# A change to a kernel

A Trainium2 kernel in raw Bass. Each change is traced through the code before it is run; then its result is given, and at the end why.

## The inputs

From the reference program:

~~~python
kernel_name = 'mk_flamingo_gated_d1_seqx_r8_5731e6'
~~~

The reference program's inputs, by name, type and shape:

~~~text
x: float32 [8, 256, 256]
ctx_2048: float32 [8, 64, 256]
itok_Sx4_0_63: int32 [256, 4]
g_xattn: float32 [1]
g_ffn: float32 [1]
L0_xattn_desc_router: float32 [64, 256]
L0_xattn_W_q: float32 [256, 256]
L0_xattn_b_q: float32 [256]
L0_ffn_gate_w: float32 [256, 8]
L0_ffn_gate_b: float32 [8]
L0_ffn_fc1_w: float32 [8, 256, 1024]
L0_ffn_fc1_b: float32 [8, 1024]
L0_ffn_fc2_w: float32 [8, 1024, 256]
L0_ffn_fc2_b: float32 [8, 256]
L0_ffn_alpha: float32 [8]
~~~

## The kernel

This version passes the check below. Parts that the changes do not touch are left out, as marked.

~~~python
from contextlib import ExitStack
import concourse.bass as bass
from concourse import mybir
ALU = mybir.AluOpType
ACT = mybir.ActivationFunctionType
AX = mybir.AxisListType
F32 = mybir.dt.float32
F16 = mybir.dt.float16
I32 = mybir.dt.int32
U32 = mybir.dt.uint32
P = 128
X_SCALE = 16.0
W_SCALE = 128.0
C_SCALE = 16.0
H_SCALE = 16.0
MASKED = -1.0e30
EPS = 1e-5
class Count:
    def __init__(self):
        self.n = 0
    def up(self, by=1):
        self.n += by
        return self.n
def flamingo_block(nc, x, ctx_sets, token_sets, g_xattn, g_ffn, desc, w_q, b_q, gate_w, gate_b,
                   fc1_w, fc1_b, fc2_w, fc2_b, alpha, out):
    B, S, D = x.shape
    NS = ctx_sets.shape[1]
    KSET = token_sets.shape[1]
    E, _, F = fc1_w.shape
    T = B * S
    NT = T // P
    GT = 4
    NG = NT // GT
    KC = D // P
    FC = F // P
    HALVES = S // P
    CAP = T + P
    TILES = (2 * T - E) // P + E
    SPARE = TILES - 2 * T // P
    W_COMB = D
    W_TOK = W_COMB + E
    ROW = W_TOK + 1
    NU = 2 * E
    NSTAGE = 4
    NX = 4
    HEAD = 8
    UNROLL = 4
    LOOPS = (TILES - HEAD) // UNROLL
# ... lines 49 to 51 left out
    xsort = nc.dram_tensor("xsort", [E * CAP + SPARE * P, ROW], I32, kind="Internal").ap()
    with ExitStack() as stack:
        def sb(name, shape, dt=F32):
            return stack.enter_context(nc.sbuf_tensor(name, shape, dt))
        def sem(name):
            return stack.enter_context(nc.semaphore(name))
# ... lines 58 to 62 left out
        stage_buf = [wstage[:, 0, :], wstage[:, 1, :],
                     w1hi[:, E - 2:E].rearrange("p e k f -> p (e k f)").bitcast(F32),
                     w2hi[:, E - 2:E].rearrange("p e f d -> p (e f d)").bitcast(F32)]
        arena = sb("arena", [P, NT, D])
        xs = arena
        xn = sb("xn", [P, GT, D])
        xn1 = w2lo[:, E - 1].rearrange("p f d -> p (f d)").bitcast(F32).rearrange("p (t d) -> p t d", t=GT)
        xnT = sb("xnT", [P, 2, 2, KC, P])
        rows = sb("rows", [P, 2, GT, ROW], I32)
        early = rows[:, :, :, :].rearrange("p g t w -> p (g t w)").bitcast(F32)
        wq_sb = early[:, 0:2 * D].rearrange("p (c d) -> p c d", c=KC)
        bq_bc = early[:, 2 * D:3 * D].rearrange("p (c q) -> p c q", c=KC)
        desc_sb = early[0:NS, 3 * D:4 * D]
        bias_rows = early[0:E * FC + KC, 4 * D:4 * D + P]
        ctx_buf = sb("ctx_buf", [P, B, D])
        ctx_hi = w1lo[:, E - 2].rearrange("p k f -> p (k f)")
        ctx_lo = w1lo[0:NS, E - 1].rearrange("p k f -> p (k f)")
        descT = sb("descT", [P, KC, NS])
        proj = sb("proj", [P, KC, NS])
# ... lines 82 to 87 left out
        gw_sb = sb("gw_sb", [P, KC, E])
        gb_bc = sb("gb_bc", [P, E])
        alpha_bc = sb("alpha_bc", [P, E])
        Q = P // 4
# ... lines 92 to 99 left out
        before = sb("before", [P, P])
# ... lines 101 to 161 left out
        tr_i = sb("tr_i", [1, TILES], I32)
# ... lines 163 to 174 left out
        bank = [stack.enter_context(nc.psum_tensor(f"bank{i}", [P, 512], F32)) for i in range(8)]
        x_in = [sem(f"x_in{g}") for g in range(NG)]
        small_in = sem("small_in")
        small2_in = sem("small2_in")
        ctx_in = sem("ctx_in")
        ctx_hi_ready = sem("ctx_hi_ready")
        ctx_ready = sem("ctx_ready")
        b2_zero = sem("b2_zero")
        b2_hi_ready = sem("b2_hi_ready")
        b2_ready = sem("b2_ready")
        comb_split_ready = sem("comb_split_ready")
        w_in = [sem(f"w_in{s}") for s in range(NSTAGE)]
        w_hi = sem("w_hi")
        w_lo = sem("w_lo")
        pool_const = sem("pool_const")
        pool_step = sem("pool_step")
        vec_const = sem("vec_const")
        vec_step = sem("vec_step")
        gates_ready = sem("gates_ready")
        descT_ps = sem("descT_ps")
        descT_sb = sem("descT_sb")
# ... lines 196 to 203 left out
        xn1_done = sem("xn1_done")
        tr1_ps = sem("tr1_ps")
        pair_used = sem("pair_used")
        tr_pairs = sem("tr_pairs")
# ... lines 208 to 211 left out
        wT_ps = sem("wT_ps")
        wT_sb = sem("wT_sb")
        attn_ps = sem("attn_ps")
        x1_ready = sem("x1_ready")
        ln2 = sem("ln2")
        xn2_done = sem("xn2_done")
        tr2_ps = sem("tr2_ps")
        hi_ready = sem("hi_ready")
        row_ready = sem("row_ready")
        logits_read = sem("logits_read")
        gdiff_ready = sem("gdiff_ready")
        gexp_ready = sem("gexp_ready")
        comb_ready = sem("comb_ready")
        picks_ready = sem("picks_ready")
        rank_ps = sem("rank_ps")
        rank_read = sem("rank_read")
        slots_ready = sem("slots_ready")
        combT_ps = sem("combT_ps")
        combT_sb = sem("combT_sb")
# ... lines 231 to 234 left out
        scattered = [sem(f"scattered{r}") for r in range(2)]
# ... lines 236 to 256 left out
        xn2_of = [xn] * (NG - 1) + [xn1]
        def unit_parts(u):
            e = u // 2
            if u % 2 == 0:
                return w1hi[:, e].rearrange("p k f -> p (k f)"), w1lo[:, e].rearrange("p k f -> p (k f)")
            return w2hi[:, e].rearrange("p k f -> p (k f)"), w2lo[:, e].rearrange("p k f -> p (k f)")
        STEPS = NG + 3
        UNITS = [1, 1, 1, 2, 2, 1, 2]
        LATE = [1, 1, 1, 1, 1, 1, 0, 0]
        unit_at = [sum(UNITS[:s]) for s in range(STEPS + 1)]
        late_at = [unit_at[-1] + sum(LATE[:i]) for i in range(HEAD + 1)]
        assert late_at[-1] == NU and all(late_at[i] >= min(2 * (i + 1), NU) for i in range(HEAD))
        stage_of = [u % NSTAGE if u < NU - 4 else u % 2 for u in range(NU)]
        before_in = [max([w for w in range(u) if stage_of[w] == stage_of[u]], default=None) for u in range(NU)]
        nth_in = [stage_of[:u + 1].count(stage_of[u]) for u in range(NU)]
        pair_at = {(1, 0): 0}
        for s in range(STEPS):
            if 0 <= s - 2 < NG:
                pair_at[(2, s - 2)] = 2 * len(pair_at)
            if s + 1 < NG:
                pair_at[(1, s + 1)] = 2 * len(pair_at)
        block = stack.enter_context(nc.Block())
        @block.sync
        def _(sp):
            def load_unit(u):
                e, s = u // 2, stage_of[u]
                if before_in[u] is not None:
                    sp.wait_ge(w_hi, before_in[u] + 1)
                    sp.wait_ge(w_lo, before_in[u] + 1)
                if u % 2 == 0:
                    src = fc1_w[e].rearrange("(k p) f -> p k f", p=P)
                    dst = stage_buf[s].rearrange("p (k f) -> p k f", k=KC)
                else:
                    src = fc2_w[e].rearrange("(k p) d -> p k d", p=P)
                    dst = stage_buf[s].rearrange("p (k d) -> p k d", k=FC)
                sp.dma_start(dst, src).then_inc(w_in[s], 16)
            def load_tokens(g):
                sp.dma_start(xs[:, g * GT:(g + 1) * GT, :], xt[:, g * GT:(g + 1) * GT, :]).then_inc(x_in[g], 16)
            load_tokens(0)
            for dst, src in (
# ... lines 297 to 304 left out
            ):
                sp.dma_start(dst, src).then_inc(small2_in, 16)
            load_tokens(1)
            for h in range(2):
                sp.dma_start(ctx_buf[h * NS:(h + 1) * NS, :, :], ctx_sets.rearrange("b n d -> n b d")).then_inc(ctx_in, 16)
            load_tokens(2)
            load_tokens(3)
            sp.wait_ge(small_in, 16 * NSMALL)
            sp.wait_ge(small2_in, 16 * NSMALL2)
            for u in range(NSTAGE):
                load_unit(u)
            sp.wait_ge(pool_const, 3)
            for k in range(SPARE):
                sp.dma_start(xsort[E * CAP + k * P:E * CAP + (k + 1) * P, :], pad_row[:, :]).then_inc(spare_out, 16)
            sp.dma_start(out[T:T + P, :], pad_row[:, 0:D].bitcast(F32)).then_inc(pad_out_init, 16)
            for u in range(NSTAGE, unit_at[-1]):
                load_unit(u)
            sp.wait_ge(pads_ready, 1)
            for e in range(E):
                at = sp.value_load(pad_at[0:1, e:e + 1], min_val=e * CAP, max_val=e * CAP + T)
                sp.dma_start(xsort[bass.ds(at, P), :], pad_row[:, :]).then_inc(pads_out, 16)
            def load_tile(i, s):
                row = sp.value_load(tr_i[0:1, bass.ds(i, 1)], min_val=0, max_val=E * CAP + (SPARE - 1) * P)
                sp.dma_start(xg[:, s, :], xsort[bass.ds(row, P), :]).then_inc(xg_in[s], 16)
            sp.wait_ge(table_ready, 1)
            for r in range(2):
                sp.wait_ge(scattered[r], 16 * 4 * GT)
            sp.wait_ge(spare_out, 16 * SPARE)
            sp.wait_ge(pads_out, 16 * E)
            for i in range(NX):
                load_tile(i, i)
            u = unit_at[-1]
            while before_in[u] < unit_at[-1]:
                load_unit(u)
                u += 1
            for i in range(NX, HEAD):
                sp.wait_ge(cur_ready, i - NX + 1)
                load_tile(i, i % NX)
                while u < NU and before_in[u] < late_at[i - NX + 1]:
                    load_unit(u)
                    u += 1
            assert u == NU
            with sp.Fori(HEAD // NX, TILES // NX) as m:
                for s in range(NX):
                    sp.wait_ge(cur_ready, m * NX + (s + 1 - NX))
                    load_tile(m * NX + s, s)
            for i in range(TILES // NX * NX, TILES):
                sp.wait_ge(cur_ready, i - NX + 1)
                load_tile(i, i % NX)
        @block.tensor
        def _(pe):
            pe.wait_ge(small_in, 16 * NSMALL)
            pe.wait_ge(pool_const, 1)
            for c in range(KC):
                mm = pe.transpose(bank[2][:, c * NS:(c + 1) * NS], desc_sb[:, c * P:(c + 1) * P], ident[0:NS, 0:NS])
            mm.then_inc(descT_ps, 1)
            nb = E * FC + KC
            pe.transpose(bank[4][:, 0:nb], bias_rows[:, :], ident[0:nb, 0:nb]).then_inc(b1T_ps, 1)
            pe.wait_ge(descT_sb, 1)
            for k in range(KC):
                for c in range(KC):
                    mm = pe.matmul(bank[3][:, k * NS:(k + 1) * NS], wq_sb[:, c, k * P:(k + 1) * P], descT[:, c, :],
                                   start=(c == 0), stop=(c == KC - 1))
            mm.then_inc(proj_ps, 1)
            pe.wait_ge(bq_ready, 1)
            for c in range(KC):
                mm = pe.matmul(bank[4][:, 2 * NS:3 * NS], bq_bc[:, c, :], descT[:, c, :],
                               start=(c == 0), stop=(c == KC - 1))
            mm.then_inc(bias_ps, 1)
            def transposed_pairs(ln, g, rows_in, done_sem, ps_sem, rhs, n, put):
                base = pair_at[(ln, g)]
                def products(j):
                    pe.wait_ge(tr_pairs, base + j + 1)
                    for t in range(2):
                        q = 2 * j + t
                        for k in range(KC):
                            mm = pe.matmul(put[:, q * n:(q + 1) * n], xnT[:, (base + j) % 2, t, k, :], rhs[:, k, :],
                                           start=(k == 0), stop=(k == KC - 1))
                    mm.then_inc(pair_used, 1)
                for j in range(2):
                    pe.wait_ge(done_sem, g * GT + 2 * j + 2)
                    if base + j >= 2:
                        pe.wait_ge(tr_pairs, base + j - 1)
                    for t in range(2):
                        for k in range(KC):
                            mm = pe.transpose(bank[(base + j) % 2][:, (t * KC + k) * P:(t * KC + k + 1) * P],
                                              rows_in[:, 2 * j + t, k * P:(k + 1) * P], ident[:, :])
                    mm.then_inc(ps_sem, 1)
                if ln == 1 and g == 0:
                    pe.wait_ge(proj_ready, 1)
                if ln == 2 and g >= 1:
                    pe.wait_ge(rank_read, g)
                products(0)
                products(1)
            def scores(g):
                if g >= 2:
                    pe.wait_ge(scores_read, g - 1)
                transposed_pairs(1, g, xn1, xn1_done, tr1_ps, proj, NS, bank[2 + g % 2])
            def attention(g):
                pe.wait_ge(wset_ready, g + 1)
                if g == 0:
                    pe.wait_ge(bias_read, HALVES)
                if g >= 3:
                    pe.wait_ge(combT_sb, g - 2)
                tb = bank[4][:, 0:GT * P // 2].bitcast(F16)
                for t in range(GT):
                    mm = pe.transpose(tb[:, t * P:(t + 1) * P], wsum[:, t, :, :].rearrange("p a n -> p (a n)"), ident16[:, :])
                mm.then_inc(wT_ps, 1)
                pe.wait_ge(wT_sb, g + 1)
                if g == 0:
                    pe.wait_ge(ctx_ready, 1)
                for j in range(2):
                    if g == 1:
                        pe.wait_ge(x1_ready, j + 1)
                    if g == 2:
                        pe.wait_ge(x1_ready, 2 + j + 1)
                    if g >= 3:
                        pe.wait_ge(init_ready, 2 * (g - 3) + j + 1)
                    for t in range(2):
                        q = 2 * j + t
                        put = bank[5 + j][:, t * D:(t + 1) * D]
                        b = (g * GT + q) // HALVES
                        pe.matmul(put, wT[:, q, :], ctx_hi[:, b * D:(b + 1) * D], start=True, stop=False)
                        mm = pe.matmul(put, wT[0:NS, q, :], ctx_lo[:, b * D:(b + 1) * D], start=False, stop=True)
                    mm.then_inc(attn_ps, 1)
            def logits(g):
                if g == 0:
                    pe.wait_ge(small2_in, 16 * NSMALL2)
                transposed_pairs(2, g, xn2_of[g], xn2_done, tr2_ps, gw_sb, E, bank[7])
            def ranks(g):
                pe.wait_ge(picks_ready, g + 1)
                if g == NG - 1:
                    pe.matmul(bank[7][:, GT * E:(GT + 1) * E], ones[:, :], earlier[:, NT, :],
                              start=True, stop=True).then_inc(count_ps, 1)
                tiles = slice(g * GT, (g + 1) * GT)
                pe.matmul(bank[7][:, 0:GT * E], before[:, :], picks[:, tiles, :].rearrange("p t e -> p (t e)"),
                          start=True, stop=False)
                pe.matmul(bank[7][:, 0:GT * E], ones[:, :], earlier[:, tiles, :].rearrange("p t e -> p (t e)"),
                          start=False, stop=True).then_inc(rank_ps, 1)
            def bias2(g):
                pe.wait_ge(comb_split_ready, g + 1)
                if g == 0:
                    pe.wait_ge(b2_ready, 1)
                pe.wait_ge(wT_sb, min(g + 3, NG))
                for t in range(GT):
                    mm = pe.transpose(bank[4][0:3 * Q, 0:GT * P // 2].bitcast(F16)[:, t * P:(t + 1) * P],
                                      comb_split[:, g % 2, t, :, :].rearrange("p a e -> p (a e)"), ident16[:, :])
                mm.then_inc(combT_ps, 1)
                pe.wait_ge(combT_sb, g + 1)
                for j in range(2):
                    pe.wait_ge(x1_ready, 2 * min(g + 2, NG - 1) + j + 1)
                    if g + 2 >= NG:
                        pe.wait_ge(init_ready, 2 * (g - 1) + j + 1)
                    for t in range(2):
                        mm = pe.matmul(bank[5 + j][:, t * D:(t + 1) * D], combT[:, 2 * j + t, :], b2_split[:, :],
                                       start=True, stop=True)
                    mm.then_inc(b2_ps, 1)
            scores(0)
            for s in range(STEPS):
                if 0 <= s - 1 < NG:
                    attention(s - 1)
                if 0 <= s - 2 < NG - 1:
                    logits(s - 2)
                if s + 1 < NG:
                    scores(s + 1)
                if s == NG + 1:
                    ranks(NG - 1)
                if 0 <= s - 3 < NG:
                    bias2(s - 3)
                if 0 <= s - 2 < NG - 1:
                    ranks(s - 2)
                if s == NG:
                    logits(NG - 1)
            def transpose_tile(i, s):
                pe.wait_ge(xg_in[s % NX], i // NX * 16 + 16 if isinstance(i, int) else (i - s % NX) * (16 // NX) + 16)
                if not (isinstance(i, int) and i < 2):
                    pe.wait_ge(xT_sb, i - 1)
                part = xg[:, s % NX, 0:D].bitcast(F16)
                tb = bank[6 + s % 2][:, 0:D].bitcast(F16)
                for q in range(2 * KC):
                    mm = pe.transpose(tb[:, q * P:(q + 1) * P], part[:, q * P:(q + 1) * P], ident16[:, :])
                mm.then_inc(xT_ps, 1)
            def fc1_operands(c, e):
                return [[w[:, bass.ds(e, 1), k, c * P:(c + 1) * P].rearrange("p a f -> p (a f)")
                         for w in (w1hi, w1lo)] for k in range(KC)]
            def fc2_operands(c, e):
                return [w[:, bass.ds(e, 1), c, :].rearrange("p a d -> p (a d)") for w in (w2hi, w2lo)]
            def fc1(i, s, c, ws):
# ... lines 493 to 503 left out
                if c % (FC // 2) == FC // 2 - 1:
                    mm.then_inc(fc1_ps, 1)
            def fc2(i, s, c, ws):
                yb = bank[4 + s % 2][:, 0:D]
                if c == 0 and not (isinstance(i, int) and i < 2):
                    pe.wait_ge(y_ready, i - 1)
                if c % (FC // 2) == 0:
                    pe.wait_ge(lo_done, i * 2 + (c // (FC // 2) + 1))
                hp = hhi[s % 2][:, c * P:(c + 1) * P]
                lp = hlo[s % 2][:, c * P:(c + 1) * P]
                for n, (h, w) in enumerate(((hp, ws[0]), (hp, ws[1]), (lp, ws[0]))):
                    mm = pe.matmul(yb, h, w, start=(c == 0 and n == 0), stop=(c == FC - 1 and n == 2))
                if c == FC - 1:
                    mm.then_inc(y_ps, 1)
            def experts(i, n):
                return nc.values_load_multi_w_load_instructions(
                    te_i[0:1, bass.ds(i, n)], engines=[mybir.EngineType.PE], min_val=0, max_val=E - 1,
                    skip_runtime_bounds_check_because="table() keeps the experts within 0 .. E - 1")[1]
# ... lines 522 to 557 left out
        def _(act):
# ... lines 559 to 566 left out
            def normalise(g, dst, rstd, shift, done_sem):
                for t in range(GT):
                    n = g * GT + t
                    act.activation(dst[:, t, :], xs[:, n, :], ACT.Identity, bias=shift[:, n:n + 1],
                                   scale=rstd[:, n:n + 1]).then_inc(done_sem, 1)
            def copy_pairs(ln, g, ps_sem, pairs=(0, 1)):
                for j in pairs:
                    u = pair_at[(ln, g)] + j
                    act.wait_ge(ps_sem, 2 * g + j + 1)
                    if u >= 2:
                        act.wait_ge(pair_used, u - 1)
                    act.activation(xnT[:, u % 2, :, :, :].rearrange("p t k q -> p (t k q)"), bank[u % 2][:, :],
                                   ACT.Copy).then_inc(tr_pairs, 1)
            def norm1(g):
                act.wait_ge(ln1, g + 1)
                if g >= 1:
                    act.wait_ge(tr1_ps, 2 * g)
                normalise(g, xn1, rstd1, shift1, xn1_done)
            def norm2(g):
                act.wait_ge(ln2, g + 1)
                if g == NG - 1:
                    act.wait_ge(tr1_ps, 2 * NG)
                elif g >= 1:
                    act.wait_ge(tr2_ps, 2 * g)
                    act.wait_ge(row_ready, g)
                normalise(g, xn2_of[g], rstd2, shift2, xn2_done)
            def rows_hi(g):
                act.wait_ge(xn2_done, (g + 1) * GT)
                if g >= 2:
                    act.wait_ge(scattered[g % 2], 16 * 2 * GT)
                act.activation(rows[:, g % 2, :, 0:P].bitcast(F16), xn2_of[g][:, :, :], ACT.Copy).then_inc(hi_ready, 1)
            def weights_hi(u):
                act.wait_ge(w_in[stage_of[u]], 16 * nth_in[u])
                if u == NU - 4:
                    act.wait_ge(w_lo, u)
                act.activation(unit_parts(u)[0], stage_buf[stage_of[u]], ACT.Copy, scale=W_SCALE).then_inc(w_hi, 1)
            def route_exp(g):
                act.wait_ge(gdiff_ready, g + 1)
                act.activation(gediff[:, g % 2, :], gdiff[:, g % 2, :], ACT.Exp).then_inc(gexp_ready, 1)
            def store_rows(g):
                act.wait_ge(init_ready, 2 * (g + 1))
                act.dma_start(out_t[:, g * GT:(g + 1) * GT, :], xs[:, g * GT:(g + 1) * GT, :]).then_inc(out_init, 16)
# ... lines 609 to 612 left out
            for s in range(STEPS):
# ... lines 614 to 630 left out
                if 0 <= s - 2 < NG - 1:
                    norm2(s - 2)
                    copy_pairs(2, s - 2, tr2_ps)
                if s + 1 < NG:
                    norm1(s + 1)
                if 0 <= s - 2 < NG:
                    rows_hi(s - 2)
                if s + 1 < NG:
                    copy_pairs(1, s + 1, tr1_ps, pairs=(0,))
                if 0 <= s - 2 < NG - 1:
                    route_exp(s - 2)
                if s + 1 < NG:
                    copy_pairs(1, s + 1, tr1_ps, pairs=(1,))
                if s == NG + 1:
                    route_exp(NG - 1)
                if 0 <= s - 3 < NG:
                    act.wait_ge(combT_ps, s - 2)
                    act.activation(combT[:, :, :].rearrange("e t p -> e (t p)"),
                                   bank[4][0:3 * Q, 0:GT * P // 2].bitcast(F16), ACT.Copy).then_inc(combT_sb, 1)
                if s == NG:
                    norm2(NG - 1)
                units = list(range(unit_at[s], unit_at[s + 1]))
                for u in units[:1]:
                    weights_hi(u)
                if s == NG:
                    copy_pairs(2, NG - 1, tr2_ps)
                for u in units[1:]:
                    weights_hi(u)
                if 0 <= s - 4 < NG:
                    store_rows(s - 4)
            store_rows(NG - 1)
            act.activation(tg_gelu[:, :], gcol[:, :], ACT.Gelu)
            def gelu(i, s, half):
                if half == 0:
                    act.wait_ge(b1_ready, i + 1)
                act.wait_ge(fc1_ps, i * 2 + (half + 1))
                if not (isinstance(i, int) and i < 2):
                    act.wait_ge(lo_done, i * 2 + (half - 3))
                for c in range(FC // 2):
                    f = half * (FC // 2) + c
                    op = act.activation(h32[s % 2][:, f * P:(f + 1) * P],
                                        bank[2 * (s % 2) + half][:, c * P:(c + 1) * P], ACT.Gelu,
                                        bias=b1cur[:, s % NX, f:f + 1], scale=1.0 / (X_SCALE * W_SCALE))
                op.then_inc(gelu_done, 1)
            def weigh(i, s):
                act.wait_ge(cur_ready, i + 1)
                act.wait_ge(y_ps, i + 1)
                if not (isinstance(i, int) and i < 2):
                    act.wait_ge(added, i * 16 - 16)
                act.activation(y_sb[:, s % 2, :], bank[4 + s % 2][:, 0:D], ACT.Copy,
                               scale=wcur[:, s % NX:s % NX + 1]).then_inc(y_ready, 1)
            act.wait_ge(out_init, 16 * NG)
            def tile(i, s, first=False):
                gelu(i, s, 0)
                if not first:
                    weigh(i - 2, s + NX - 2)
                gelu(i, s, 1)
# ... lines 688 to 699 left out
        def _(v):
            done = Count()
            def row_stats(g, tiles, mv, stats_done):
                for t in tiles:
                    v.bn_stats(stats[:, g * GT + t, :], xs[:, g * GT + t, :]).then_inc(vec_step, 1)
                v.wait_ge(vec_step, done.up(len(tiles)))
                for t in tiles:
                    v.bn_aggr(mv[:, g * GT + t, :], stats[:, g * GT + t, :]).then_inc(stats_done, 1)
            def norm1_stats(g):
                v.wait_ge(x_in[g], 16)
                row_stats(g, range(GT), mv1, stats1)
# ... lines 711 to 805 left out
            def route(g):
                v.wait_ge(pair_used, pair_at[(2, g)] + 2)
                v.scalar_tensor_tensor(out=logit[:, :, :], in0=bank[7][:, 0:GT * E].rearrange("p (t e) -> p t e", t=GT),
                                       scalar=1.0 / X_SCALE, in1=gb_bc[:, :].unsqueeze(1).to_broadcast([P, GT, E]),
                                       op0=ALU.mult, op1=ALU.add).then_inc(vec_step, 1)
                v.wait_ge(vec_step, done.up())
                for t in range(GT):
                    v.max(gtop[:, g % 2, t, :], logit[:, t, :]).then_inc(vec_step, 1)
                v.wait_ge(vec_step, done.up(GT))
                v.tensor_tensor(gdiff[:, g % 2, :], gtop[:, g % 2, :, 1], gtop[:, g % 2, :, 0], ALU.subtract).then_inc(gdiff_ready, 1)
                for t in range(GT):
                    v.max_index(gtopi[:, g % 2, t, :], gtop[:, g % 2, t, :], logit[:, t, :]).then_inc(vec_step, 1)
                v.wait_ge(vec_step, done.up(GT))
                v.tensor_copy(gtop2f[:, :, :], gtopi[:, g % 2, :, 0:2]).then_inc(vec_step, 1)
                v.wait_ge(vec_step, done.up())
                v.tensor_tensor(onehot[:, :, :, :].rearrange("p t k e -> p (t k) e"),
                                iota64[:, 0:E].unsqueeze(1).to_broadcast([P, GT * 2, E]),
                                gtop2f[:, :, :].rearrange("p t k -> p (t k)").unsqueeze(2).to_broadcast([P, GT * 2, E]),
                                ALU.is_equal).then_inc(vec_step, 1)
                v.wait_ge(vec_step, done.up())
                tiles = slice(g * GT, (g + 1) * GT)
                v.tensor_tensor(picks[:, tiles, :], onehot[:, :, 0, :], onehot[:, :, 1, :], ALU.add).then_inc(vec_step, 1)
                v.wait_ge(vec_step, done.up())
                e2, gate = gediff[:, g % 2, :], tg[:, 1:2]
                def add_picks(t):
                    n = g * GT + t
                    v.tensor_tensor(earlier[:, n + 1, :], earlier[:, n, :], picks[:, n, :], ALU.add).then_inc(
                        picks_ready if t == GT - 1 else vec_step, 1)
                add_picks(0)
                v.wait_ge(gexp_ready, g + 1)
                v.tensor_scalar(gden[:, :], e2, 1.0, None, ALU.add).then_inc(vec_step, 1)
                v.wait_ge(vec_step, done.up(2))
                add_picks(1)
                v.reciprocal(gden[:, :], gden[:, :]).then_inc(vec_step, 1)
                v.wait_ge(vec_step, done.up(2))
                add_picks(2)
                v.tensor_scalar(gpair[:, :, 0], gden[:, :], gate, None, ALU.mult).then_inc(vec_step, 1)
                v.scalar_tensor_tensor(out=gpair[:, :, 1], in0=gden[:, :], scalar=gate, in1=e2,
                                       op0=ALU.mult, op1=ALU.mult).then_inc(vec_step, 1)
                v.wait_ge(vec_step, done.up(3))
                add_picks(3)
                v.tensor_tensor(oh_tmp[:, :, :, :].rearrange("p t k e -> p (t k) e"),
                                onehot[:, :, :, :].rearrange("p t k e -> p (t k) e"),
                                gpair[:, :, :].rearrange("p t k -> p (t k)").unsqueeze(2).to_broadcast([P, GT * 2, E]),
                                ALU.mult).then_inc(vec_step, 1)
                v.wait_ge(vec_step, done.up())
                v.wait_ge(picks_ready, g + 1)
                v.tensor_tensor(comb[:, g % 2, :, :], oh_tmp[:, :, 0, :], oh_tmp[:, :, 1, :], ALU.add).then_inc(vec_step, 1)
                v.wait_ge(vec_step, done.up())
                v.tensor_tensor(comb[:, g % 2, :, :], comb[:, g % 2, :, :],
                                alpha_bc[:, :].unsqueeze(1).to_broadcast([P, GT, E]), ALU.mult).then_inc(comb_ready, 1)
                v.wait_ge(comb_ready, g + 1)
                if g >= 2:
                    v.wait_ge(combT_ps, g - 1)
                parts = comb_split[:, g % 2, :, :, :]
                v.tensor_copy(parts[:, :, 0:2, 0:E],
                              comb[:, g % 2, :, :].unsqueeze(2).to_broadcast([P, GT, 2, E])).then_inc(vec_step, 1)
                v.wait_ge(vec_step, done.up())
                v.tensor_tensor(parts[:, :, 2, 0:E], comb[:, g % 2, :, :], parts[:, :, 0, 0:E],
                                ALU.subtract).then_inc(comb_split_ready, 1)
            def slots(g):
                v.wait_ge(rank_ps, g + 1)
# ... lines 868 to 875 left out
                if g >= 2:
                    v.wait_ge(scattered[g % 2], 16 * 2 * GT)
                v.tensor_scalar(rows[:, g % 2, :, W_COMB:W_TOK].bitcast(F32), comb[:, g % 2, :, :],
                                1.0 / (H_SCALE * W_SCALE), None, ALU.mult)
                v.tensor_copy(slot_i[:, g, :, :], slot_f[:, :, :]).then_inc(slots_ready, 1)
            def start_output(g):
                for j in range(2):
                    v.wait_ge(b2_ps, 2 * g + j + 1)
                    v.wait_ge(xn2_done, (g + 1) * GT)
                    pair = xs[:, g * GT + 2 * j:g * GT + 2 * j + 2, :].rearrange("p t d -> p (t d)")
                    v.scalar_tensor_tensor(out=pair, in0=bank[5 + j][:, :], scalar=1.0 / W_SCALE, in1=pair,
                                           op0=ALU.mult, op1=ALU.add).then_inc(init_ready, 1)
            def weights_lo(u):
                v.wait_ge(w_hi, u + 1)
                if u == NU - 1:
                    v.wait_ge(row_ready, NG)
                hi, lo = unit_parts(u)
                v.scalar_tensor_tensor(out=lo, in0=stage_buf[stage_of[u]], scalar=W_SCALE, in1=hi,
                                       op0=ALU.mult, op1=ALU.subtract).then_inc(w_lo, 1)
            def split_constants():
                v.wait_ge(ctx_hi_ready, 1)
                v.scalar_tensor_tensor(out=ctx_lo, in0=ctx_buf[0:NS, :, :].rearrange("p b d -> p (b d)"), scalar=C_SCALE,
                                       in1=ctx_hi[0:NS, :], op0=ALU.mult, op1=ALU.subtract).then_inc(ctx_ready, 1)
                v.wait_ge(b2_hi_ready, 1)
                r = slice(Q, Q + E)
                v.scalar_tensor_tensor(out=b2_split[r, :], in0=b2_sb[r, :], scalar=W_SCALE, in1=b2_split[r, :],
                                       op0=ALU.mult, op1=ALU.subtract).then_inc(b2_ready, 1)
            def table():
                v.wait_ge(count_ps, 1)
                v.tensor_tensor(cnt[:, :], bank[7][:, GT * E:(GT + 1) * E], region[:, :], ALU.subtract).then_inc(vec_step, 1)
                v.tensor_copy(pad_at[:, :], bank[7][0:1, GT * E:(GT + 1) * E]).then_inc(pads_ready, 1)
                v.wait_ge(vec_step, done.up())
                v.tensor_scalar(cnt_i[:, :], cnt[:, :], float(P - 1), None, ALU.add).then_inc(vec_step, 1)
                v.wait_ge(vec_step, done.up())
                v.tensor_single_scalar(tl_i[:, :], cnt_i[:, :], 7, op=ALU.logical_shift_right).then_inc(vec_step, 1)
                v.wait_ge(vec_step, done.up())
                v.tensor_scalar(tl[:, :], tl_i[:, :], 1.0, None, ALU.max).then_inc(vec_step, 1)
                v.wait_ge(vec_step, done.up())
                v.tensor_tensor_scan(ctl[:, :], ones[:, 0:E], tl[:, :], 0.0, ALU.mult, ALU.add).then_inc(vec_step, 1)
                v.wait_ge(vec_step, done.up())
                v.tensor_tensor(over[:, :, :], ctl[0:1, :].unsqueeze(1).to_broadcast([1, TILES, E]),
                                iota_t[:, :].unsqueeze(2).to_broadcast([1, TILES, E]), ALU.is_le).then_inc(vec_step, 1)
                v.wait_ge(vec_step, done.up())
                v.tensor_tensor(over2[:, :, :], over[:, :, :], tl[0:1, :].unsqueeze(1).to_broadcast([1, TILES, E]),
# ... lines 920 to 922 left out
                v.tensor_reduce(tc_f[:, :], over2[:, :, :], AX.X, ALU.add).then_inc(vec_step, 1)
                v.tensor_scalar(te_i[:, :], te_f[:, :], float(E - 1), None, ALU.min).then_inc(vec_step, 1)
                v.wait_ge(vec_step, done.up(2))
                v.tensor_tensor(tc_f[:, :], iota_t[:, :], tc_f[:, :], ALU.subtract).then_inc(vec_step, 1)
                v.wait_ge(vec_step, done.up())
                v.tensor_scalar(tc_f[:, :], tc_f[:, :], float(P), None, ALU.mult).then_inc(vec_step, 1)
                v.wait_ge(vec_step, done.up())
                v.scalar_tensor_tensor(out=tr_i[:, :], in0=te_f[:, :], scalar=float(CAP), in1=tc_f[:, :],
                                       op0=ALU.mult, op1=ALU.add).then_inc(table_ready, 1)
            norm1_stats(1)
            for s in range(STEPS):
# ... lines 934 to 936 left out
                if s == 0:
                    split_constants()
                if 0 <= s - 1 < NG:
                    add_attention(s - 1)
                if s + 2 < NG:
                    norm1_stats(s + 2)
                units = list(range(unit_at[max(s - 1, 0)], unit_at[s]))
                for u in units[:1]:
                    weights_lo(u)
                if 0 <= s - 2 < NG:
                    route(s - 2)
                if 0 <= s - 3 < NG and s < NG + 1:
                    start_output(s - 3)
                if 0 <= s - 2 < NG:
                    slots(s - 2)
                if s == NG + 1:
                    table()
                for u in units[1:] + (list(range(unit_at[s], unit_at[s + 1])) if s == STEPS - 1 else []):
                    weights_lo(u)
                if 0 <= s - 3 < NG and s >= NG + 1:
                    start_output(s - 3)
            def expert_of(i):
                return v.value_load(te_i[0:1, bass.ds(i, 1)], min_val=0, max_val=E - 1)
            def fetch(i, s, e):
                v.wait_ge(xT_ps, i + 1)
                if not (isinstance(i, int) and i < 2):
                    v.wait_ge(fc1_ps, i * 2 - 2)
                v.tensor_copy(xT[:, s % 2, :, :, :].rearrange("p a k q -> p (a k q)"),
                              bank[6 + s % 2][:, 0:D].bitcast(F16)).then_inc(xT_sb, 1)
                if not (isinstance(i, int) and i < NX):
                    v.wait_ge(gelu_done, i * 2 + (2 - 2 * NX))
                v.tensor_copy(b1cur[:, s % NX, :], b1T[:, bass.ds(e, 1), :].rearrange("p a f -> p (a f)")).then_inc(b1_ready, 1)
            def keep(i, s, e):
                if not (isinstance(i, int) and i < NX):
                    v.wait_ge(added, i * 16 + (16 - 16 * NX))
                v.tensor_copy(wcur[:, s % NX:s % NX + 1], xg[:, s % NX, bass.ds(e + W_COMB, 1)].bitcast(F32))
                v.tensor_copy(tokcur[:, s % NX:s % NX + 1], xg[:, s % NX, W_TOK:ROW].bitcast(U32)).then_inc(cur_ready, 1)
            def split(i, s, half):
                c = slice(half * (F // 2), (half + 1) * (F // 2))
                v.wait_ge(gelu_done, i * 2 + (half + 1))
                if not (isinstance(i, int) and i < 2):
                    v.wait_ge(y_ps, i - 1)
                v.tensor_scalar(hhi[s % 2][:, c], h32[s % 2][:, c], H_SCALE, None, ALU.mult).then_inc(hi_done, 1)
                v.wait_ge(hi_done, i * 2 + (half + 1))
                v.scalar_tensor_tensor(out=hlo[s % 2][:, c], in0=h32[s % 2][:, c], scalar=H_SCALE,
                                       in1=hhi[s % 2][:, c], op0=ALU.mult, op1=ALU.subtract).then_inc(lo_done, 1)
            def tile(i, s, e, e1, nxt=True, first=False):
                if nxt:
                    fetch(i + 1, s + 1, e)
                if not first:
                    keep(i - 1, s + NX - 1, e1)
                split(i, s, 0)
                split(i, s, 1)
# ... lines 990 to 1008 left out
        def _(pool):
# ... lines 1010 to 1020 left out
            pool.iota(iota_i[:, :], pattern=[[1, NS]], base=0, channel_multiplier=0)
            pool.iota(iota_ti[:, :], pattern=[[1, TILES]], base=0, channel_multiplier=0).then_inc(pool_const, 1)
            pool.iota(pad_row[:, W_TOK:ROW], pattern=[[0, 1]], base=T, channel_multiplier=1).then_inc(pool_const, 1)
            def rstd_shift(mv, rstd, shift, g, scale, stats_done, ln_done):
                r = slice(g * GT, (g + 1) * GT)
                pool.wait_ge(stats_done, (g + 1) * GT)
                pool.tensor_scalar(rstd[:, r], mv[:, r, 1], EPS, scale ** -2, ALU.add, ALU.mult).then_inc(pool_step, 1)
                pool.tensor_scalar(shift[:, r], mv[:, r, 0], -1.0, None, ALU.mult).then_inc(pool_step, 1)
                pool.wait_ge(pool_step, step.up(2))
                pool.tensor_tensor(rstd[:, r], rstd[:, r], neg_half[:, :], ALU.pow).then_inc(pool_step, 1)
                pool.wait_ge(pool_step, step.up())
                pool.tensor_tensor(shift[:, r], shift[:, r], rstd[:, r], ALU.mult).then_inc(ln_done, 1)
            def rows_lo(g):
                if g >= 2:
                    pool.wait_ge(scattered[g % 2], 16 * 2 * GT)
                pool.wait_ge(hi_ready, g + 1)
                for t in range(GT):
                    pool.iota(rows[:, g % 2, t, W_TOK:ROW], pattern=[[0, 1]], base=(g * GT + t) * P,
                              channel_multiplier=1)
                pool.tensor_tensor(rows[:, g % 2, :, P:2 * P].bitcast(F16), xn2_of[g][:, :, :],
                                   rows[:, g % 2, :, 0:P].bitcast(F16), ALU.subtract).then_inc(row_ready, 1)
            def scatter(g):
                pool.wait_ge(slots_ready, g + 1)
                pool.wait_ge(row_ready, g + 1)
                for t in range(GT):
                    for k in range(2):
                        pool.indirect_dma_start(
                            out=xsort[:, :], out_offset=bass.IndirectOffsetOnAxis(ap=slot_i[:, g, t, k:k + 1], axis=0),
                            in_=rows[:, g % 2, t, :], in_offset=None).then_inc(scattered[g % 2], 16)
            rstd_shift(mv1, rstd1, shift1, 0, 1.0, stats1, ln1)
            rstd_shift(mv1, rstd1, shift1, 1, 1.0, stats1, ln1)
            for s in range(STEPS):
                if 0 <= s - 1 < NG:
                    rstd_shift(mv2, rstd2, shift2, s - 1, X_SCALE, stats2, ln2)
                if s + 2 < NG:
                    rstd_shift(mv1, rstd1, shift1, s + 2, 1.0, stats1, ln1)
                if 0 <= s - 2 < NG:
                    rows_lo(s - 2)
                    scatter(s - 2)
            def add_tile(i, s):
                pool.wait_ge(y_ready, i + 1)
                if not (isinstance(i, int) and i == 0):
                    pool.wait_ge(added, i * 16)
                pool.sem_inc(add_started, 1)
                pool.indirect_dma_start(
                    out=out[:, :], out_offset=bass.IndirectOffsetOnAxis(ap=tokcur[:, s:s + 1], axis=0),
                    in_=y_sb[:, s % 2, :], in_offset=None, compute_op=ALU.add).then_inc(added, 16)
            pool.wait_ge(out_init, 16 * NG)
            pool.wait_ge(pad_out_init, 16)
# ... lines 1070 to 1074 left out
            for i in range(TILES // NX * NX, TILES):
                add_tile(i, i % NX)
            pool.wait_ge(added, TILES * 16)
_INS = ['x', 'ctx_2048', 'itok_Sx4_0_63', 'g_xattn', 'g_ffn', 'L0_xattn_desc_router', 'L0_xattn_W_q',
        'L0_xattn_b_q', 'L0_ffn_gate_w', 'L0_ffn_gate_b', 'L0_ffn_fc1_w', 'L0_ffn_fc1_b', 'L0_ffn_fc2_w',
        'L0_ffn_fc2_b', 'L0_ffn_alpha']
def kernel(**inputs):
# ... lines 1082 to 1087 left out
    for name in _INS:
        a = _np.ascontiguousarray(inputs[name])
        arrays[f"in_{name}_dram"] = a
        args.append(nc.dram_tensor(f"in_{name}_dram", a.shape, _mybir.dt.from_np(a.dtype), kind="ExternalInput").ap())
    shape = inputs['x'].shape
    tokens = shape[0] * shape[1]
    out = nc.dram_tensor("out_dram", [tokens + 128, shape[2]], _mybir.dt.float32, kind="ExternalOutput").ap()
# ... lines 1095 to 1098 left out
~~~

## The check

Each version is built for the chip and then run in the instruction-level simulator with its race detector on. The run must end, and the outputs must be finite and agree with the reference within bounds. A version can fail by a data race, a semaphore race, a deadlock, NaN or inf, wrong values, a read of memory that it has not written, or a refusal by the build. The simulator fills memory that was never written with NaN and refuses most reads of bytes that still belong to an earlier tile.

## Change 1, to the kernel above

~~~diff
--- before.py
+++ after.py
@@ -69,6 +69,7 @@
         xn1 = w2lo[:, E - 1].rearrange("p f d -> p (f d)").bitcast(F32).rearrange("p (t d) -> p t d", t=GT)
         xnT = sb("xnT", [P, 2, 2, KC, P])
         rows = sb("rows", [P, 2, GT, ROW], I32)
+        stage_buf.append(rows[:, :, :, :].rearrange("p g t w -> p (g t w)")[:, 0:KC * F].bitcast(F32))
         early = rows[:, :, :, :].rearrange("p g t w -> p (g t w)").bitcast(F32)
         wq_sb = early[:, 0:2 * D].rearrange("p (c d) -> p c d", c=KC)
         bq_bc = early[:, 2 * D:3 * D].rearrange("p (c q) -> p c q", c=KC)
@@ -183,7 +184,7 @@
         b2_hi_ready = sem("b2_hi_ready")
         b2_ready = sem("b2_ready")
         comb_split_ready = sem("comb_split_ready")
-        w_in = [sem(f"w_in{s}") for s in range(NSTAGE)]
+        w_in = [sem(f"w_in{s}") for s in range(NSTAGE + 1)]
         w_hi = sem("w_hi")
         w_lo = sem("w_lo")
         pool_const = sem("pool_const")
@@ -218,7 +219,8 @@
         tr2_ps = sem("tr2_ps")
         hi_ready = sem("hi_ready")
         row_ready = sem("row_ready")
-        logits_read = sem("logits_read")
+        last_row_ready = sem("last_row_ready")
+        tokens_ready = sem("tokens_ready")
         gdiff_ready = sem("gdiff_ready")
         gexp_ready = sem("gexp_ready")
         comb_ready = sem("comb_ready")
@@ -266,7 +268,7 @@
         unit_at = [sum(UNITS[:s]) for s in range(STEPS + 1)]
         late_at = [unit_at[-1] + sum(LATE[:i]) for i in range(HEAD + 1)]
         assert late_at[-1] == NU and all(late_at[i] >= min(2 * (i + 1), NU) for i in range(HEAD))
-        stage_of = [u % NSTAGE if u < NU - 4 else u % 2 for u in range(NU)]
+        stage_of = [u % NSTAGE if u < NU - 4 else (0, 1, NSTAGE, 0)[u - NU + 4] for u in range(NU)]
         before_in = [max([w for w in range(u) if stage_of[w] == stage_of[u]], default=None) for u in range(NU)]
         nth_in = [stage_of[:u + 1].count(stage_of[u]) for u in range(NU)]
         pair_at = {(1, 0): 0}
@@ -323,28 +325,31 @@
             for e in range(E):
                 at = sp.value_load(pad_at[0:1, e:e + 1], min_val=e * CAP, max_val=e * CAP + T)
                 sp.dma_start(xsort[bass.ds(at, P), :], pad_row[:, :]).then_inc(pads_out, 16)
-            def load_tile(i, s):
-                row = sp.value_load(tr_i[0:1, bass.ds(i, 1)], min_val=0, max_val=E * CAP + (SPARE - 1) * P)
+            def first_row(i):
+                return sp.value_load(tr_i[0:1, bass.ds(i, 1)], min_val=0, max_val=E * CAP + (SPARE - 1) * P)
+            def load_tile(i, s, row=None):
+                row = first_row(i) if row is None else row
                 sp.dma_start(xg[:, s, :], xsort[bass.ds(row, P), :]).then_inc(xg_in[s], 16)
             sp.wait_ge(table_ready, 1)
+            first_rows = [first_row(i) for i in range(NX)]
             for r in range(2):
                 sp.wait_ge(scattered[r], 16 * 4 * GT)
             sp.wait_ge(spare_out, 16 * SPARE)
             sp.wait_ge(pads_out, 16 * E)
             for i in range(NX):
-                load_tile(i, i)
+                load_tile(i, i, first_rows[i])
             u = unit_at[-1]
-            while before_in[u] < unit_at[-1]:
+            while (before_in[u] or 0) < unit_at[-1]:
                 load_unit(u)
                 u += 1
-            for i in range(NX, HEAD):
+            for i in range(NX, HEAD + NX):
                 sp.wait_ge(cur_ready, i - NX + 1)
                 load_tile(i, i % NX)
-                while u < NU and before_in[u] < late_at[i - NX + 1]:
+                while u < NU and (before_in[u] or 0) < late_at[i - NX + 1]:
                     load_unit(u)
                     u += 1
             assert u == NU
-            with sp.Fori(HEAD // NX, TILES // NX) as m:
+            with sp.Fori(HEAD // NX + 1, TILES // NX) as m:
                 for s in range(NX):
                     sp.wait_ge(cur_ready, m * NX + (s + 1 - NX))
                     load_tile(m * NX + s, s)
@@ -371,16 +376,8 @@
                 mm = pe.matmul(bank[4][:, 2 * NS:3 * NS], bq_bc[:, c, :], descT[:, c, :],
                                start=(c == 0), stop=(c == KC - 1))
             mm.then_inc(bias_ps, 1)
-            def transposed_pairs(ln, g, rows_in, done_sem, ps_sem, rhs, n, put):
+            def transpose_pairs(ln, g, rows_in, done_sem, ps_sem):
                 base = pair_at[(ln, g)]
-                def products(j):
-                    pe.wait_ge(tr_pairs, base + j + 1)
-                    for t in range(2):
-                        q = 2 * j + t
-                        for k in range(KC):
-                            mm = pe.matmul(put[:, q * n:(q + 1) * n], xnT[:, (base + j) % 2, t, k, :], rhs[:, k, :],
-                                           start=(k == 0), stop=(k == KC - 1))
-                    mm.then_inc(pair_used, 1)
                 for j in range(2):
                     pe.wait_ge(done_sem, g * GT + 2 * j + 2)
                     if base + j >= 2:
@@ -390,16 +387,25 @@
                             mm = pe.transpose(bank[(base + j) % 2][:, (t * KC + k) * P:(t * KC + k + 1) * P],
                                               rows_in[:, 2 * j + t, k * P:(k + 1) * P], ident[:, :])
                     mm.then_inc(ps_sem, 1)
+            def multiply_pairs(ln, g, rhs, n, put):
+                base = pair_at[(ln, g)]
                 if ln == 1 and g == 0:
                     pe.wait_ge(proj_ready, 1)
                 if ln == 2 and g >= 1:
                     pe.wait_ge(rank_read, g)
-                products(0)
-                products(1)
+                for j in range(2):
+                    pe.wait_ge(tr_pairs, base + j + 1)
+                    for t in range(2):
+                        q = 2 * j + t
+                        for k in range(KC):
+                            mm = pe.matmul(put[:, q * n:(q + 1) * n], xnT[:, (base + j) % 2, t, k, :], rhs[:, k, :],
+                                           start=(k == 0), stop=(k == KC - 1))
+                    mm.then_inc(pair_used, 1)
             def scores(g):
                 if g >= 2:
                     pe.wait_ge(scores_read, g - 1)
-                transposed_pairs(1, g, xn1, xn1_done, tr1_ps, proj, NS, bank[2 + g % 2])
+                transpose_pairs(1, g, xn1, xn1_done, tr1_ps)
+                multiply_pairs(1, g, proj, NS, bank[2 + g % 2])
             def attention(g):
                 pe.wait_ge(wset_ready, g + 1)
                 if g == 0:
@@ -430,7 +436,7 @@
             def logits(g):
                 if g == 0:
                     pe.wait_ge(small2_in, 16 * NSMALL2)
-                transposed_pairs(2, g, xn2_of[g], xn2_done, tr2_ps, gw_sb, E, bank[7])
+                multiply_pairs(2, g, gw_sb, E, bank[7])
             def ranks(g):
                 pe.wait_ge(picks_ready, g + 1)
                 if g == NG - 1:
@@ -464,6 +470,7 @@
                 if 0 <= s - 1 < NG:
                     attention(s - 1)
                 if 0 <= s - 2 < NG - 1:
+                    transpose_pairs(2, s - 2, xn, xn2_done, tr2_ps)
                     logits(s - 2)
                 if s + 1 < NG:
                     scores(s + 1)
@@ -471,6 +478,8 @@
                     ranks(NG - 1)
                 if 0 <= s - 3 < NG:
                     bias2(s - 3)
+                if s == NG:
+                    transpose_pairs(2, NG - 1, xn1, xn2_done, tr2_ps)
                 if 0 <= s - 2 < NG - 1:
                     ranks(s - 2)
                 if s == NG:
@@ -637,6 +646,8 @@
                     rows_hi(s - 2)
                 if s + 1 < NG:
                     copy_pairs(1, s + 1, tr1_ps, pairs=(0,))
+                if s == NG:
+                    norm2(NG - 1)
                 if 0 <= s - 2 < NG - 1:
                     route_exp(s - 2)
                 if s + 1 < NG:
@@ -647,13 +658,11 @@
                     act.wait_ge(combT_ps, s - 2)
                     act.activation(combT[:, :, :].rearrange("e t p -> e (t p)"),
                                    bank[4][0:3 * Q, 0:GT * P // 2].bitcast(F16), ACT.Copy).then_inc(combT_sb, 1)
+                units = list(range(unit_at[s], unit_at[s + 1]))
                 if s == NG:
-                    norm2(NG - 1)
-                units = list(range(unit_at[s], unit_at[s + 1]))
+                    copy_pairs(2, NG - 1, tr2_ps)
                 for u in units[:1]:
                     weights_hi(u)
-                if s == NG:
-                    copy_pairs(2, NG - 1, tr2_ps)
                 for u in units[1:]:
                     weights_hi(u)
                 if 0 <= s - 4 < NG:
@@ -888,10 +897,14 @@
             def weights_lo(u):
                 v.wait_ge(w_hi, u + 1)
                 if u == NU - 1:
-                    v.wait_ge(row_ready, NG)
+                    v.wait_ge(last_row_ready, 1)
                 hi, lo = unit_parts(u)
                 v.scalar_tensor_tensor(out=lo, in0=stage_buf[stage_of[u]], scalar=W_SCALE, in1=hi,
                                        op0=ALU.mult, op1=ALU.subtract).then_inc(w_lo, 1)
+            def rows_lo(g):
+                v.wait_ge(hi_ready, g + 1)
+                v.tensor_tensor(rows[:, g % 2, :, P:2 * P].bitcast(F16), xn2_of[g][:, :, :],
+                                rows[:, g % 2, :, 0:P].bitcast(F16), ALU.subtract).then_inc(last_row_ready, 1)
             def split_constants():
                 v.wait_ge(ctx_hi_ready, 1)
                 v.scalar_tensor_tensor(out=ctx_lo, in0=ctx_buf[0:NS, :, :].rearrange("p b d -> p (b d)"), scalar=C_SCALE,
@@ -943,6 +956,8 @@
                 units = list(range(unit_at[max(s - 1, 0)], unit_at[s]))
                 for u in units[:1]:
                     weights_lo(u)
+                if s - 2 == NG - 1:
+                    rows_lo(NG - 1)
                 if 0 <= s - 2 < NG:
                     route(s - 2)
                 if 0 <= s - 3 < NG and s < NG + 1:
@@ -1030,19 +1045,23 @@
                 pool.tensor_tensor(rstd[:, r], rstd[:, r], neg_half[:, :], ALU.pow).then_inc(pool_step, 1)
                 pool.wait_ge(pool_step, step.up())
                 pool.tensor_tensor(shift[:, r], shift[:, r], rstd[:, r], ALU.mult).then_inc(ln_done, 1)
+            def row_tokens(g):
+                return pool.iota(rows[:, g % 2, :, W_TOK:ROW].rearrange("p t a -> p (t a)"), pattern=[[P, GT]],
+                                 base=g * GT * P, channel_multiplier=1)
             def rows_lo(g):
                 if g >= 2:
                     pool.wait_ge(scattered[g % 2], 16 * 2 * GT)
                 pool.wait_ge(hi_ready, g + 1)
-                for t in range(GT):
-                    pool.iota(rows[:, g % 2, t, W_TOK:ROW], pattern=[[0, 1]], base=(g * GT + t) * P,
-                              channel_multiplier=1)
+                row_tokens(g)
                 pool.tensor_tensor(rows[:, g % 2, :, P:2 * P].bitcast(F16), xn2_of[g][:, :, :],
                                    rows[:, g % 2, :, 0:P].bitcast(F16), ALU.subtract).then_inc(row_ready, 1)
-            def scatter(g):
+            def scatter(g, tiles):
                 pool.wait_ge(slots_ready, g + 1)
-                pool.wait_ge(row_ready, g + 1)
-                for t in range(GT):
+                if g < NG - 1:
+                    pool.wait_ge(row_ready, g + 1)
+                else:
+                    pool.wait_ge(last_row_ready, 1)
+                for t in tiles:
                     for k in range(2):
                         pool.indirect_dma_start(
                             out=xsort[:, :], out_offset=bass.IndirectOffsetOnAxis(ap=slot_i[:, g, t, k:k + 1], axis=0),
@@ -1054,9 +1073,16 @@
                     rstd_shift(mv2, rstd2, shift2, s - 1, X_SCALE, stats2, ln2)
                 if s + 2 < NG:
                     rstd_shift(mv1, rstd1, shift1, s + 2, 1.0, stats1, ln1)
+                if 0 <= s - 3 < NG:
+                    scatter(s - 3, range(GT // 2, GT))
+                if 0 <= s - 2 < NG - 1:
+                    rows_lo(s - 2)
+                if s - 2 == NG - 1:
+                    pool.wait_ge(scattered[(NG - 1) % 2], 16 * 2 * GT)
+                    row_tokens(NG - 1).then_inc(tokens_ready, 1)
+                    pool.wait_ge(tokens_ready, 1)
                 if 0 <= s - 2 < NG:
-                    rows_lo(s - 2)
-                    scatter(s - 2)
+                    scatter(s - 2, range(GT // 2))
             def add_tile(i, s):
                 pool.wait_ge(y_ready, i + 1)
                 if not (isinstance(i, int) and i == 0):
~~~

### Trace

1. The hunks, in order.
 - `stage_buf.append(rows...[:, 0:KC * F])`: a fifth weight stage on the bytes of `rows`.
 - `w_in` gains one semaphore. `logits_read` goes; `last_row_ready` and `tokens_ready` arrive.
 - `stage_of` puts the last four units in stages 0, 1, NSTAGE, 0.
 - SP: `first_row`, `first_rows`, `before_in[u] or 0`, static tile loads to HEAD+NX, `Fori` from HEAD//NX+1.
 - PE: `transposed_pairs` is split into `transpose_pairs` and `multiply_pairs`; the last transposes move ahead of `ranks(2)`.
 - ACT: `norm2(NG - 1)` and its `copy_pairs` move earlier.
 - Vector: `rows_lo(NG - 1)` is new, and `weights_lo(NU - 1)` waits `last_row_ready`.
 - Pool: `row_tokens` is one iota, `scatter` is cut in halves over two steps, and the last group's subtract leaves this engine.

2. Sizes. `UNITS` sums to 10 and `LATE` to 6, so NU=16 and E=8. A pair of tiles fills a bank, 2·KC·128=512, so KC=2 and D=256. `xn1` needs GT·D=1024 fp32 from FC·256 fp16, so FC=8 and F=1024. `UNITS` has 7 entries, one per step, so NG=4, T=2048, TILES=31+8=39, SPARE=7. ROW=265, so `rows` holds 2·4·265=2120 words and the stage takes 2048. It fits, and no SBUF is added.

3. Stage tables. Units 0..11 use u%4; 12→0, 13→1, 14→4, 15→0. `before_in`: 10→6, 11→7, 12→8, 13→9, 14→None, 15→12. `nth_in[14]`=1 and `nth_in[15]`=5 (units 0, 4, 8, 12, 15). `load_unit` tests `is not None`, so unit 14 issues without a weight wait. The loop `while (before_in[u] or 0) < unit_at[-1]` loads 10..14 and stops at 15, since 12 is not below 10.

4. Can unit 14's load overwrite rows still being scattered? SP first executes `sp.wait_ge(scattered[r], 16 * 4 * GT)`, 256 on each. Each group issues 8 scatters, 128 counts, and each parity has two groups. The Trainium skill's DMA page says only the full count means all data landed; 256 is every count there is. Engine accesses to `rows` precede those scatters: slots through `slots_ready`, ACT and Vector halves through `hi_ready` and `last_row_ready`, Pool through `row_ready` or `tokens_ready`. The early weights were used before `rows_hi(0)`. Overlap is excluded.

5. Unit 15 into stage 0. `load_unit(15)` waits `w_hi` and `w_lo` ≥ 13, so unit 12 is consumed. It is issued at i=6, where `late_at[3]`=13 exceeds 12, the point where the former unit 14 issued under the same waits. Unit 12's hi write onto stage 2 still has `act.wait_ge(w_lo, u)`, 12, so units 10 and 11 are finished. `assert u == NU` holds after i=6.

6. Tile loads. Static i runs 4..11, with `late_at` index up to 8 of 9 entries. `Fori(3, 9)` covers 12..35 and the tail 36..38: every tile once. `first_rows` is read after `table_ready`, and `tr_i` is not written again.

7. Pair order. `pair_at` gives (1,0)=0, (1,1)=2, (1,2)=4, (2,0)=6, (1,3)=8, (2,1)=10, (2,2)=12, (2,3)=14. PE at s=4: `attention(3)`, transposes and products for (2,2), `bias2(1)`, transposes for (2,3), `ranks(2)`, products for (2,3). Banks 0 and 1 are reused after `tr_pairs` ≥ 13 and 14, the ACT copies of pairs 12 and 13. ACT overwrites `xnT` after `pair_used` ≥ 13 and 14. `transpose_pairs(2, s - 2, xn)` names the right buffer for groups 0..2, and group 3 uses `xn1`.

8. Does s=4 deadlock? ACT: `norm2(2)`, copies 12 and 13, `rows_hi(2)`, `norm2(3)`, `route_exp(2)`, combT copy, copies 14 and 15. `norm2(3)` needs `ln2` 4, from Pool's first action at s=4, fed by Vector's `add_attention(3)` ahead of `route(2)` (body partly left out). It needs `tr1_ps` 8, from `scores(3)` at s=2, which also frees `xn1`. `route_exp(2)` needs `gdiff_ready`, which needs `pair_used` 14, already issued on PE. `bias2(1)` needs `x1_ready` 8 for its products; the combT copy needs its transposes and not the later transposes. Those then find `xn2_done` 16. `multiply_pairs(2, 3)` waits `rank_read` 3, from `slots(2)` after `ranks(2)`. No cycle.

9. Split scatters. Group 0: tiles 0, 1 at s=2 and 2, 3 at s=3. Group 1: s=3 and s=4. `rows_lo(2)`, `rows_hi(2)` and `slots(2)` wait `scattered[0]` ≥ 128, all at s=4, with group 0's last half issued on Pool at s=3. Group 2 increments only after `slots_ready` 3 and `row_ready` 3, so 128 has one meaning. Group 3 waits `scattered[1]` ≥ 128, whose last half goes out at s=4. Its second half goes at s=6, inside STEPS=7.

10. Token column. The pattern `[[P, GT]]`, base g·512, multiplier 1 gives g·512+128t+p, equal to the former (g·4+t)·128+p. The view merges t with a size-1 axis, four words of stride 265; the destination is SBUF, legal for GpSimd. For group 3 the iota increments `tokens_ready`, which Pool awaits before scattering. For groups 0..2 it precedes the subtract that carries `row_ready` on the same per-core queue; both are partition-local, and the scatter waits for that count.

11. Vector `rows_lo(3)` at s=5 waits `hi_ready` 4. ACT's `rows_hi(3)` waited `xn2_done` 16 and `scattered[1]` 128, so both the source and the overwritten half are ordered. ACT is not waiting on Vector's later `route(3)` there: its s=4 units 5 and 6 need only loads whose buffers units 1 and 2 released. Pool's iota touches column 264, Vector words 128..255, slots 256..263: disjoint.

12. `row_ready` now ends at 3. Its printed waits are `norm2` up to 2 and `scatter` up to 3. `weights_lo(15)`, overwriting `xn1`, waits `last_row_ready`; the PE reads of `xn1` finished before `tr2_ps` 8, which routing and the tiles depend on. No printed line uses `logits_read`.

13. Forecast: no printed step shows a failure. The riskiest new access is unit 14's DMA into `rows`; `sp.wait_ge(scattered[r], 16 * 4 * GT)` closes it. What remains is the builder's treatment of the merged view and unseen uses of the changed semaphores. The version should pass.

Verdict before the run: it passes the check (chance of passing: 87 in 100).

### Result

The version passed the check.

## Why change 1 passed

A near version failed with a semaphore race:

~~~text
SemaphoreRace: DVE (I-5757) increments semaphore 151:row_ready from 3 to 4 and is not ordered after Pool (I-6736)'s wait for it >= 3, which can be met by Pool (I-6732) (incremented it to 3) and also by this update: on hardware the wait may pass after either.
~~~

From that version to this one:

~~~diff
--- before.py
+++ after.py
@@ -220,4 +220,5 @@
         hi_ready = sem("hi_ready")
         row_ready = sem("row_ready")
+        last_row_ready = sem("last_row_ready")
         tokens_ready = sem("tokens_ready")
         gdiff_ready = sem("gdiff_ready")
@@ -897,5 +898,5 @@
                 v.wait_ge(w_hi, u + 1)
                 if u == NU - 1:
-                    v.wait_ge(row_ready, NG)
+                    v.wait_ge(last_row_ready, 1)
                 hi, lo = unit_parts(u)
                 v.scalar_tensor_tensor(out=lo, in0=stage_buf[stage_of[u]], scalar=W_SCALE, in1=hi,
@@ -904,5 +905,5 @@
                 v.wait_ge(hi_ready, g + 1)
                 v.tensor_tensor(rows[:, g % 2, :, P:2 * P].bitcast(F16), xn2_of[g][:, :, :],
-                                rows[:, g % 2, :, 0:P].bitcast(F16), ALU.subtract).then_inc(row_ready, 1)
+                                rows[:, g % 2, :, 0:P].bitcast(F16), ALU.subtract).then_inc(last_row_ready, 1)
             def split_constants():
                 v.wait_ge(ctx_hi_ready, 1)
@@ -1057,5 +1058,8 @@
             def scatter(g, tiles):
                 pool.wait_ge(slots_ready, g + 1)
-                pool.wait_ge(row_ready, g + 1)
+                if g < NG - 1:
+                    pool.wait_ge(row_ready, g + 1)
+                else:
+                    pool.wait_ge(last_row_ready, 1)
                 for t in tiles:
                     for k in range(2):
~~~

The easiest place to break was the handshake for finished rows, because the last group's low half moved from Pool to Vector. In the near version Vector's `rows_lo` still incremented `row_ready`. The message shows DVE raising it from 3 to 4 with nothing ordering that after Pool's wait for at least 3, which is likely `scatter(2, ...)`.

The printed path into Vector's increment supplies neither that order nor an order after Pool's third increment, which would also make it safe. It waits `hi_ready`; ACT's `rows_hi(3)` waits for group 1's scatters, whose last half Pool issues before group 2's subtract and before the blamed wait. Vector's increment could therefore stand in for Pool's third.

The rule comes from the message: a wait must not be meetable by a different, unordered increment. The passing version gives Vector `last_row_ready`. Only Pool now increments `row_ready`, up to 3, and `scatter` asks it for at most 3. Group 3 and `weights_lo(NU - 1)` wait on `last_row_ready`, which has one increment. In the kernel before the change, all four `row_ready` increments came from Pool's own `rows_lo`, which kept the count single-sourced. The effect of the near version on a chip is not run.

The trace in hindsight. The forecast was right. Step 12 came nearest, recounting `row_ready` to 3 with waits up to 2 in `norm2` and 3 in `scatter`. It did not ask which engine makes each increment, the point on which the near version failed. Step 9 did ask that kind of question, but about `scattered[0]`. The closing step named unit 14's DMA instead; the 256 counts in step 4 do order it. The result settles, for the simulator, the merged token view of step 10 and the uses of changed semaphores in unprinted lines. Step 8 rested partly on the left-out body of `add_attention`.

To carry over. When one group's work moves to another engine but keeps incrementing a shared semaphore, check, for every earlier wait on it, whether the new increment is ordered after that wait or after the increments that the wait counts; a separate semaphore for that group closes the question here.
